# A change to a kernel

A Trainium2 kernel in raw Bass. Each change is traced through the code before it is run; then its result is given, and at the end why.

## The inputs

The reference program's inputs, by name, type and shape:

~~~text
L0_attn_hidden_states: float32 [2, 1024, 512]
L0_attn_Wq: float32 [512, 1024]
L0_attn_Wk: float32 [512, 1024]
L0_attn_Wv: float32 [512, 2048]
L0_attn_Wg: float32 [512, 2048]
L0_attn_Ws: float32 [512, 1024]
L0_attn_Wo: float32 [2048, 512]
L0_attn_g_norm_weight: float32 [128]
L0_ffn_w_router: float32 [2, 512]
L0_ffn_w_fc: float32 [2, 2048, 512]
L0_ffn_w_proj: float32 [2, 512, 2048]
~~~

## The kernel

This version passes the check below. Parts that the changes do not touch are left out, as marked.

~~~python
from contextlib import ExitStack
import concourse.bass as bass
from concourse import mybir
F32 = mybir.dt.float32
F32R = mybir.dt.float32r
I32 = mybir.dt.int32
ALU = mybir.AluOpType
ACT = mybir.ActivationFunctionType
AX = mybir.AxisListType
P = 128
BATCH, SEQ, D = 2, 1024, 512
TOK = BATCH * SEQ
TILES = TOK // P
KC = D // P
EPS = 1e-5
EXPERTS, HIDDEN = 2, 2048
HT = HIDDEN // P
GROUP = 512
GROUPS = TOK // GROUP
SLOTS = GROUPS + 1
BLOCK = GROUP // 2
BLOCKS = TOK // BLOCK
GT = GROUP // P
RT = 4
RING = 4
GATHERS = 6
AHEAD = 2
assert HT % RING == 0 and HT == TILES
HEADS, DK, DV, M = 16, 64, 128, 64
PAIRS = HEADS // 2
CHUNK = P
UNIT = 512
UC = UNIT // CHUNK
UNITS = TOK // UNIT
HALVES = SEQ // UNIT
CLAMP = 32.0
QKS = KC * 3 * P
VG = KC * 4 * P
WO = 2 * D
PIECE = 1024
PIECES = [(0, QKS // 2), (QKS // 2, QKS // 2), (QKS, PIECE), (QKS + PIECE, PIECE), (QKS + VG, WO)]
def phase_constants(nc, top):
    c = {}
    c["ident"] = top.enter_context(nc.sbuf_tensor("ident", [P, P], F32))
    c["causal"] = top.enter_context(nc.sbuf_tensor("causal", [P, P], F32))
    c["ones"] = top.enter_context(nc.sbuf_tensor("ones", [P, P], F32))
    c["later"] = top.enter_context(nc.sbuf_tensor("later", [P, P], F32))
    c["minus_half"] = top.enter_context(nc.sbuf_tensor("minus_half", [P, TILES], F32))
    const_set = top.enter_context(nc.semaphore("const_set"))
    const_done = top.enter_context(nc.semaphore("const_done"))
    with nc.Block() as block:
        @block.gpsimd
        def _(pool):
            pool.memset(c["ident"][:], 0.0).then_inc(const_set, 1)
            pool.memset(c["causal"][:], 1.0).then_inc(const_set, 1)
            pool.memset(c["later"][:], 1.0).then_inc(const_set, 1)
            pool.memset(c["ones"][:], 1.0)
            pool.memset(c["minus_half"][:], -0.5)
            pool.wait_ge(const_set, 3)
            pool.affine_select(out=c["ident"][:], in_=c["ident"][:], compare_op=ALU.not_equal, fill=1.0,
                               base=0, pattern=[[-1, P]], channel_multiplier=1).then_inc(const_done, 1)
            pool.affine_select(out=c["causal"][:], in_=c["causal"][:], compare_op=ALU.is_ge, fill=0.0,
                               base=0, pattern=[[1, P]], channel_multiplier=-1).then_inc(const_done, 1)
            pool.affine_select(out=c["later"][:], in_=c["later"][:], compare_op=ALU.is_gt, fill=0.0,
                               base=0, pattern=[[-1, P]], channel_multiplier=1).then_inc(const_done, 1)
            pool.wait_ge(const_done, 3)
    return c
def phase_feed_forward(nc, top, tag, c, x_in, router, wff, watt, xres, norms, aw, half_weight, gather_row, slot_table, sorted_rows, slot_rows,
                       sorted_marks=None, y_out=None):
    with ExitStack() as ctx:
        sb = lambda n, s, d=F32: ctx.enter_context(nc.sbuf_tensor(tag + n, s, d))
        sem = lambda n: top.enter_context(nc.semaphore(tag + n))
        wdiff = norms["wdiff"]
        rows = sb("rt_router", [P, EXPERTS, D]) if x_in is not None else None
        stats = sb("rt_stats", [P, TILES, 6])
        mv, vare, nmean, rstd, shift = (norms[n] for n in ("mv", "vare", "nmean", "rstd", "shift"))
        gap = sb("rt_gap", [P, TILES])
        is1 = sb("rt_is1", [P, TILES])
        mag = sb("rt_mag", [P, TILES])
        em = sb("rt_em", [P, TILES])
        cum = sb("rt_cum", [P, TILES])
        zero = sb("rt_zero", [P, TILES])
        tok_i = sb("rt_tok_i", [P, TILES], I32)
        tok = sb("rt_tok", [P, TILES])
        rest = sb("rt_rest", [P, TILES])
        base = sb("rt_base", [P, TILES])
        behind = sb("rt_behind", [P, TILES])
        pos = sb("rt_pos", [P, TILES])
        row_i = sb("rt_row_i", [P, TILES], I32)
# ... lines 90 to 94 left out
        table = sb("rt_table", [P, 2, 8])
        in_loaded = [sem(f"rt_in_loaded{i}") for i in range(TILES // RT)] if x_in is not None else []
        iota_done = sem("rt_iota")
        if x_in is not None:
            r_loaded, var_ready, rstd_done, shift_done = sem("rt_r_loaded"), sem("rt_var_ready"), sem("rt_rstd_done"), sem("rt_shift_done")
        xn_done = sem("rt_xn_done")
        mag_done = sem("rt_mag_done")
        em_done = sem("rt_em_done")
        is1_done = sem("rt_is1_done")
        rank_mm = sem("rt_rank_mm")
        rows_ready = sem("rt_rows_ready")
        scattered = sem("rt_scattered")
        table_ready = sem("rt_table_ready")
        dve_step = sem("rt_dve_step")
        stage = sb("ff_stage", [P, RING, 2 * D])
        w_hi = sb("ff_w_hi", [P, RING, 2 * D], F32R)
        w_lo = sb("ff_w_lo", [P, RING, 2 * D], F32R)
        xg = sb("ff_xg", [P, GT, D])
        xT_hi = sb("ff_xT_hi", [P, KC, GROUP], F32R)
        xT_lo = sb("ff_xT_lo", [P, KC, GROUP], F32R)
        square = sb("ff_square", [P, 2, GROUP])
        factor = sb("ff_factor", [P, 2, GROUP])
        a = sb("ff_a", [P, 2, GROUP])
        a_hi = sb("ff_a_hi", [P, RING, GROUP], F32R)
        a_lo = sb("ff_a_lo", [P, RING, GROUP], F32R)
        y = sb("ff_y", [P, GT, D])
        xn_rest = sb("ff_xn_rest", [P, TILES - 2 * GT - 2, D])
        ps_y = [ctx.enter_context(nc.psum_tensor(f"{tag}ff_ps_y{t}", [P, D], F32)) for t in range(GT)]
        ps_h = [ctx.enter_context(nc.psum_tensor(f"{tag}ff_ps_h{t}", [P, GROUP], F32)) for t in range(2)]
        ps_x = [ctx.enter_context(nc.psum_tensor(f"{tag}ff_ps_x{t}", [P, GROUP], F32)) for t in range(2)]
        ps_later, ps_total = ps_y[0][:, 0:TILES], ps_y[0][:, TILES:2 * TILES]
        w_loaded = [sem(f"ff_w_loaded{r}") for r in range(RING)]
        x_loaded = sem("ff_x_loaded")
        w_hi_done = sem("ff_w_hi_done")
        w_lo_done = sem("ff_w_lo_done")
        x_turned = sem("ff_x_turned")
        x_hi_done = sem("ff_x_hi_done")
        x_lo_done = sem("ff_x_lo_done")
        up_done = sem("ff_up_done")
        square_done = sem("ff_square_done")
        factor_done = sem("ff_factor_done")
        a_done = sem("ff_a_done")
        a_hi_done = sem("ff_a_hi_done")
        a_lo_done = sem("ff_a_lo_done")
        down_done = sem("ff_down_done")
        y_act = sem("ff_y_act")
        y_dve = sem("ff_y_dve")
        y_stored = sem("ff_y_stored")
        y_free = sem("ff_y_free")
        if y_out is not None:
            marks = sb("rt_marks", [P, TILES, 2])
            late = sb("ff_late", [P, BLOCK // P, 2])
            late_i = sb("ff_late_i", [P, BLOCK // P], I32)
            ring = [xn_rest[:, n, :] for n in range(GATHERS)]
            loaded = [sem(f"ff_loaded{n}") for n in range(GATHERS)]
            marks_ready, marked, late_loaded, late_known = sem("rt_marks_ready"), sem("rt_marked"), sem("ff_late_loaded"), sem("ff_late_known")
            added, stored = sem("ff_added"), sem("ff_stored")
            back_loaded, back_added, back_stored = sem("ff_back_loaded"), sem("ff_back_added"), sem("ff_back_stored")
        block = ctx.enter_context(nc.Block())
        steps = range(TILES // RT)
        tiles = lambda g: slice(g * RT, (g + 1) * RT)
        piece_step = HT // (len(PIECES) - 1)
        takes_piece = lambda j, t: x_in is not None and isinstance(j, int) and j == GROUPS - 1 and t % piece_step == 0
        def normed(i):
            for room in (xg, y, a):
                if i < room.shape[1]:
                    return room[:, i, :]
                i -= room.shape[1]
            return xn_rest[:, i, :]
        def all_slots(engine, slot_body):
            with engine.Fori(0, GROUPS - 1) as j:
                slot_body(j, GROUP, GROUP)
            slot_body(GROUPS - 1, GROUP, BLOCK)
            slot_body(GROUPS, BLOCK, 0)
        @block.sync
        def _(sp):
            if x_in is not None:
                for g in steps:
                    sp.dma_start(xres[:, tiles(g), :], x_in.rearrange("(i p) d -> p i d", p=P)[:, tiles(g), :]).then_inc(in_loaded[g], 16)
                    if g == 0:
                        sp.dma_start(rows[:, :, :], router.rearrange("e d -> (e d)").partition_broadcast(P).rearrange("p (e d) -> p e d", e=EXPERTS)).then_inc(r_loaded, 16)
            def load_w(tile0, t):
                sp.dma_start(stage[:, t % RING, :], wff[bass.ds(tile0 + t % HT, 1), :, :].rearrange("a p n -> (a p) n")).then_inc(w_loaded[t % RING], 16)
            sp.wait_ge(table_ready, 1)
            first = sp.value_load(slot_table[0:1, 0, 0:1], min_val=0, max_val=HT)
            for t in range(AHEAD):
                load_w(first, t)
            sp.wait_ge(scattered, 16 * TILES)
            sp.dma_start(xg[:, :, :], sorted_rows[0:GROUP, :].rearrange("(i p) d -> p i d", p=P)).then_inc(x_loaded, 16)
            for t in range(AHEAD, RING):
                load_w(first, t)
            def slot_body(j, width, after):
                tile0 = sp.value_load(slot_table[0:1, 0, bass.ds(j, 1)], min_val=0, max_val=HT)
                if after:
                    tile0_next = sp.value_load(slot_table[0:1, 0, bass.ds(j + 1, 1)], min_val=0, max_val=HT)
                for t in range(RING, HT + RING):
                    if after and t == 2 * RING:
                        sp.wait_ge(x_turned, j * KC + KC)
                        if after == GROUP:
                            row = (j + 1) * GROUP
                        else:
                            row = sp.value_load(slot_table[0:1, 1, GROUPS:SLOTS], min_val=0, max_val=TOK - BLOCK)
                        sp.dma_start(xg[:, 0:after // P, :], sorted_rows[bass.ds(row, after), :].rearrange("(i p) d -> p i d", p=P)).then_inc(x_loaded, 16)
                        if y_out is not None and after == BLOCK:
                            sp.wait_ge(marked, 16 * TILES)
                            sp.dma_start(late[:, :, :], sorted_marks[bass.ds(row, BLOCK), :].rearrange("(i p) c -> p i c", p=P)).then_inc(late_loaded, 16)
                    if takes_piece(j, t):
                        piece = t // piece_step - 1
                        col, width_p = PIECES[piece]
                        if piece > 0:
                            sp.wait_ge(aw["piece_lo"], piece + 1)
                        sp.dma_start(aw["stage"][:, 0:width_p], watt[0, :, col:col + width_p]).then_inc(aw["piece_loaded"], 16)
                    if after or t < HT:
                        sp.wait_ge(w_hi_done, j * HT + t + 1)
                        sp.wait_ge(w_lo_done, j * HT + t + 1)
                        load_w(tile0 if t < HT else tile0_next, t)
            all_slots(sp, slot_body)
            if y_out is not None:
                for i in range(TILES):
                    sp.wait_ge(added, i + 1)
                    sp.dma_start(y_out[i * P:(i + 1) * P, :], xres[:, i, :]).then_inc(stored, 16)
                sp.wait_ge(stored, 16 * TILES)
        @block.gpsimd
        def _(pool):
            pool.iota(tok_i[:], pattern=[[P, TILES]], base=0, channel_multiplier=1).then_inc(iota_done, 1)
            pool.iota(slot_i[:], pattern=[[1, BLOCKS]], base=0, channel_multiplier=0).then_inc(iota_done, 1)
            def norm(g):
                pool.wait_ge(var_ready, g + 1)
                pool.tensor_tensor(rstd[:, tiles(g)], vare[:, tiles(g)], c["minus_half"][:, tiles(g)], ALU.pow).then_inc(rstd_done, 1)
                pool.wait_ge(rstd_done, g + 1)
                pool.tensor_tensor(shift[:, tiles(g)], nmean[:, tiles(g)], rstd[:, tiles(g)], ALU.mult).then_inc(shift_done, 1)
            def scatter(g):
                pool.wait_ge(rows_ready, g + 1)
                for i in range(g * RT, (g + 1) * RT):
                    pool.indirect_dma_start(out=sorted_rows, out_offset=bass.IndirectOffsetOnAxis(ap=row_i[:, i:i + 1], axis=0),
                                            in_=normed(i), in_offset=None).then_inc(scattered, 16)
            if x_in is not None:
                norm(0)
            for g in steps:
                if x_in is not None and g + 1 in steps:
                    norm(g + 1)
                scatter(g)
            if y_out is not None:
                pool.wait_ge(marks_ready, 1)
                for i in range(TILES):
                    pool.indirect_dma_start(out=sorted_marks, out_offset=bass.IndirectOffsetOnAxis(ap=row_i[:, i:i + 1], axis=0),
                                            in_=marks[:, i, :], in_offset=None).then_inc(marked, 16)
            def finish():
                pool.wait_ge(scattered, 16 * TILES)
                for i in range(TILES):
                    if i >= GATHERS:
                        pool.wait_ge(added, i - GATHERS + 1)
                    pool.indirect_dma_start(out=ring[i % GATHERS], out_offset=None, in_=slot_rows,
                                            in_offset=bass.IndirectOffsetOnAxis(ap=gather_row[:, i:i + 1], axis=0)).then_inc(loaded[i % GATHERS], 16)
                pool.wait_ge(late_known, 1)
                pool.wait_ge(stored, 16 * TILES)
                for i in range(BLOCK // P):
                    pool.indirect_dma_start(out=y[:, i, :], out_offset=None, in_=y_out,
                                            in_offset=bass.IndirectOffsetOnAxis(ap=late_i[:, i:i + 1], axis=0)).then_inc(back_loaded, 16)
                for i in range(BLOCK // P):
                    pool.wait_ge(back_added, i + 1)
                    pool.indirect_dma_start(out=y_out, out_offset=bass.IndirectOffsetOnAxis(ap=late_i[:, i:i + 1], axis=0),
                                            in_=y[:, i, :], in_offset=None).then_inc(back_stored, 16)
                pool.wait_ge(back_stored, 16 * (BLOCK // P))
            def slot_body(j, width, after):
                if y_out is not None and not after:
                    finish()
                    return
                for t in range(HT):
                    if takes_piece(j, t):
                        piece = t // piece_step
                        col, width_p = PIECES[piece]
                        pool.wait_ge(aw["piece_hi"], piece + 1)
                        pool.tensor_tensor(aw["lo"][:, col:col + width_p], aw["stage"][:, 0:width_p],
                                           aw["hi"][:, col:col + width_p].bitcast(F32), ALU.subtract).then_inc(aw["piece_lo"], 1)
                pool.wait_ge(y_act, j * 2 + width // P // 2 + 1)
                pool.wait_ge(y_dve, j * 2 + width // P // 2 + 1)
# ... lines 272 to 274 left out
            pool.sem_inc(y_free, 1)
            if x_in is not None:
                pool.sem_inc(aw["piece_lo"], 1)
            all_slots(pool, slot_body)
            pool.wait_ge(scattered, 16 * TILES)
        @block.scalar
        def _(act):
            for g in steps:
                if x_in is not None:
                    act.wait_ge(shift_done, g + 1)
                for i in range(g * RT, (g + 1) * RT):
                    act.activation(normed(i), xres[:, i, :], ACT.Identity, bias=shift[:, i:i + 1],
                                   scale=rstd[:, i:i + 1]).then_inc(xn_done, 1)
            act.wait_ge(mag_done, 1)
            act.activation(em[:], mag[:], ACT.Exp, scale=-1.0).then_inc(em_done, 1)
            def split_w(j, t):
                act.wait_ge(w_loaded[t % RING], (j * (HT // RING) + t // RING + 1) * 16)
                act.wait_ge(down_done, j * HT + t + 1)
                act.activation(w_hi[:, t % RING, :], stage[:, t % RING, :], ACT.Copy).then_inc(w_hi_done, 1)
            def split_x(j, width, k0, k1):
                for k in range(k0, k1):
                    act.wait_ge(x_turned, j * KC + k + 1)
                    act.activation(xT_hi[:, k, 0:width], ps_x[k % 2][:, 0:width], ACT.Copy).then_inc(x_hi_done, 1)
            act.sem_inc(w_hi_done, RING)
            act.sem_inc(y_act, 1)
            act.sem_inc(square_done, 2)
            act.wait_ge(down_done, RING)
            for t in range(AHEAD):
                split_w(0, t)
            split_x(0, GROUP, 0, KC)
            def slot_body(j, width, after):
                for t in range(HT):
                    if t == 0:
                        split_w(j, AHEAD)
                    act.wait_ge(up_done, j * HT + t + 1)
                    act.activation(square[:, t % 2, 0:width], ps_h[t % 2][:, 0:width], ACT.Square).then_inc(square_done, 1)
                    if 0 < t < HT - AHEAD:
                        split_w(j, t + AHEAD)
                    if after and t == HT - 1:
                        split_x(j + 1, after, 0, 2)
                    act.wait_ge(a_done, j * HT + t + 1)
                    act.activation(a_hi[:, t % RING, 0:width], a[:, t % 2, 0:width], ACT.Copy).then_inc(a_hi_done, 1)
                    if after and t + AHEAD >= HT:
                        split_w(j, t + AHEAD)
                    if takes_piece(j, t - piece_step // 2):
                        piece = t // piece_step
                        col, width_p = PIECES[piece]
                        act.wait_ge(aw["piece_loaded"], (piece + 1) * 16)
                        act.activation(aw["hi"][:, col:col + width_p], aw["stage"][:, 0:width_p], ACT.Copy).then_inc(aw["piece_hi"], 1)
                if after:
                    split_x(j + 1, after, 2, KC)
                elif y_out is not None:
                    return
                act.wait_ge(y_free, j + 1)
                act.wait_ge(down_done, j * HT + HT + RING)
                for i in range(0, width // P, 2):
                    act.activation(y[:, i, :], ps_y[i][:, :], ACT.Copy).then_inc(y_act, 1)
            all_slots(act, slot_body)
        @block.vector
        def _(dve):
            n = [0]
            def step(ins):
                n[0] += 1
                ins.then_inc(dve_step, 1)
                dve.wait_ge(dve_step, n[0])
            def statistics(g):
                dve.wait_ge(in_loaded[g], 16)
                for i in range(g * RT, (g + 1) * RT):
                    last = dve.bn_stats(stats[:, i, :], xres[:, i, :])
                step(last)
                for i in range(g * RT, (g + 1) * RT):
                    last = dve.bn_aggr(mv[:, i, :], stats[:, i, :])
                step(last)
                dve.tensor_scalar(nmean[:, tiles(g)], mv[:, tiles(g), 0], -1.0, None, ALU.mult)
                dve.tensor_scalar(vare[:, tiles(g)], mv[:, tiles(g), 1], EPS, None, ALU.add).then_inc(var_ready, 1)
            def route(g):
                for i in range(g * RT, (g + 1) * RT):
                    dve.wait_ge(xn_done, i + 1)
                    last = dve.tensor_tensor_reduce(out=(square, square, factor, factor)[i % RT][:, i % 2, :], in0=normed(i), in1=wdiff[:], scale=1.0, scalar=0.0,
                                                    op0=ALU.mult, op1=ALU.add, accum_out=gap[:, i:i + 1])
                step(last)
                at = tiles(g)
                dve.tensor_scalar(is1[:, at], gap[:, at], 0.0, None, ALU.is_lt).then_inc(is1_done, 1)
                dve.wait_ge(is1_done, g + 1)
                step(dve.tensor_tensor(base[:, at], is1[:, at], rest[:, at], ALU.mult))
                dve.tensor_tensor(base[:, at], base[:, at], tok[:, at], ALU.add)
                dve.wait_ge(rank_mm, 2 * g + 2)
                step(dve.tensor_tensor_scan(out=cum[:, at], data0=ps_total[:, at], data1=zero[:, at],
                                            initial=cum[:, g * RT - 1:g * RT] if g else 0.0, op0=ALU.add, op1=ALU.add))
                step(dve.tensor_tensor(behind[:, at], ps_later[:, at], cum[:, at], ALU.subtract))
                step(dve.tensor_tensor(pos[:, at], base[:, at], behind[:, at], ALU.add))
                dve.tensor_copy(row_i[:, at], pos[:, at]).then_inc(rows_ready, 1)
            dve.memset(zero[:], 0.0)
            dve.wait_ge(iota_done, 2)
            dve.tensor_copy(slot[:], slot_i[:])
            step(dve.tensor_copy(tok[:], tok_i[:]))
            dve.tensor_scalar(rest[:], tok[:], -1.0, float(TOK), ALU.mult, ALU.add)
            if x_in is not None:
                statistics(0)
                dve.wait_ge(r_loaded, 16)
                step(dve.tensor_tensor(wdiff[:], rows[:, 0, :], rows[:, 1, :], ALU.subtract))
            for g in steps:
                if x_in is not None and g + 1 in steps:
                    statistics(g + 1)
                route(g)
            dve.scalar_tensor_tensor(out=mag[:], in0=gap[:], scalar=-1.0, in1=gap[:], op0=ALU.mult, op1=ALU.max).then_inc(mag_done, 1)
            step(dve.tensor_scalar(border[:, 0:1], cum[:, TILES - 1:TILES], -1.0, float(TOK), ALU.mult, ALU.add))
            dve.tensor_scalar(blocks[:], slot[:], float(BLOCK), border[:, 0:1], ALU.mult, ALU.is_lt)
            step(dve.tensor_scalar(table[:, 1, 0:GROUPS], slot[:, 0:GROUPS], float(GROUP), float(BLOCK), ALU.mult, ALU.add))
            dve.tensor_reduce(border[:, 1:2], blocks[:], op=ALU.add, axis=AX.X)
            step(dve.tensor_scalar(table[:, 0, 0:GROUPS], table[:, 1, 0:GROUPS], border[:, 0:1], None, ALU.is_ge))
            step(dve.tensor_reduce(border[:, 2:3], table[:, 0, 0:GROUPS], op=ALU.add, axis=AX.X))
            step(dve.tensor_scalar(border[:, 2:3], border[:, 2:3], -2.0, float(1 + 2 * GROUPS), ALU.mult, ALU.add))
            step(dve.tensor_tensor(table[:, 0, GROUPS:SLOTS], border[:, 2:3], border[:, 1:2], ALU.subtract))
            dve.tensor_copy(border[:, 5:6], table[:, 0, GROUPS:SLOTS])
            step(dve.tensor_scalar(border[:, 3:4], border[:, 1:2], -1.0, 0.0, ALU.add, ALU.max))
            step(dve.tensor_scalar(table[:, 1, GROUPS:SLOTS], border[:, 3:4], float(BLOCK), None, ALU.mult))
            dve.tensor_copy(slot_table[:, 1, GROUPS:SLOTS], table[:, 1, GROUPS:SLOTS])
            dve.tensor_scalar(slot_table[:, 0, 0:SLOTS], table[:, 0, 0:SLOTS], float(HT), None, ALU.mult).then_inc(table_ready, 1)
            step(dve.tensor_scalar(behind[:], pos[:], table[:, 1, GROUPS:SLOTS], None, ALU.subtract))
            step(dve.tensor_scalar(inside[:], behind[:], 0.0, None, ALU.is_ge))
            step(dve.scalar_tensor_tensor(out=inside[:], in0=behind[:], scalar=float(BLOCK), in1=inside[:], op0=ALU.is_lt, op1=ALU.mult))
            step(dve.scalar_tensor_tensor(out=inside[:], in0=is1[:], scalar=border[:, 5:6], in1=inside[:], op0=ALU.is_equal, op1=ALU.mult))
            if y_out is None:
                step(dve.tensor_scalar(border[:, 4:5], table[:, 1, GROUPS:SLOTS], -1.0, float(TOK), ALU.mult, ALU.add))
                step(dve.scalar_tensor_tensor(out=pos[:], in0=inside[:], scalar=border[:, 4:5], in1=pos[:], op0=ALU.mult, op1=ALU.add))
            dve.tensor_copy(gather_row[:], pos[:])
            dve.wait_ge(em_done, 1)
            step(dve.tensor_scalar(em[:], em[:], 1.0, None, ALU.add))
            step(dve.reciprocal(half_weight[:], em[:]))
            step(dve.tensor_scalar(half_weight[:], half_weight[:], 0.5, None, ALU.mult))
            if y_out is not None:
                dve.tensor_copy(marks[:, :, 0], tok[:])
                step(dve.tensor_tensor(marks[:, :, 1], half_weight[:], inside[:], ALU.mult))
                dve.tensor_tensor(half_weight[:], half_weight[:], marks[:, :, 1], ALU.subtract).then_inc(marks_ready, 1)
            def split_w(j, t):
                dve.wait_ge(w_hi_done, j * HT + t + 1 + RING)
                dve.tensor_tensor(w_lo[:, t % RING, :], stage[:, t % RING, :], w_hi[:, t % RING, :].bitcast(F32),
                                  ALU.subtract).then_inc(w_lo_done, 1)
            def split_x(j, width, k0, k1):
                for k in range(k0, k1):
                    dve.wait_ge(x_hi_done, j * KC + k + 1)
                    dve.tensor_tensor(xT_lo[:, k, 0:width], ps_x[k % 2][:, 0:width], xT_hi[:, k, 0:width].bitcast(F32),
                                      ALU.subtract).then_inc(x_lo_done, 1)
            dve.sem_inc(w_lo_done, RING)
            dve.sem_inc(y_dve, 1)
            dve.sem_inc(factor_done, 2)
# ... lines 422 to 425 left out
            def add_row(i):
                dve.wait_ge(loaded[i % GATHERS], 16 * (i // GATHERS + 1))
                dve.scalar_tensor_tensor(out=xres[:, i, :], in0=ring[i % GATHERS], scalar=half_weight[:, i:i + 1],
                                         in1=xres[:, i, :], op0=ALU.mult, op1=ALU.add).then_inc(added, 1)
            def slot_body(j, width, after):
                finishes = y_out is not None and not after
                if finishes:
                    dve.wait_ge(late_loaded, 16)
                    dve.tensor_copy(late_i[:, :], late[:, :, 0]).then_inc(late_known, 1)
                for t in range(HT):
# ... lines 436 to 442 left out
                        late_tiles = t - (HT - behind_by)
                        for i in (t - behind_by,) if late_tiles < 0 else (HT - 2 * behind_by + 2 * late_tiles, HT - 2 * behind_by + 2 * late_tiles + 1):
                            add_row(i)
                    if 0 < t < HT - AHEAD:
                        split_w(j, t + AHEAD)
                    if after and t == HT - 1:
                        split_x(j + 1, after, 0, 2)
                    dve.wait_ge(a_hi_done, j * HT + t + 1)
                    dve.tensor_tensor(a_lo[:, t % RING, 0:width], a[:, t % 2, 0:width], a_hi[:, t % RING, 0:width].bitcast(F32),
                                      ALU.subtract).then_inc(a_lo_done, 1)
                    if after and t + AHEAD >= HT:
                        split_w(j, t + AHEAD)
                if after:
                    split_x(j + 1, after, 2, KC)
                if finishes:
                    dve.wait_ge(back_loaded, 16 * (BLOCK // P))
                    dve.wait_ge(down_done, j * HT + HT + RING)
                    for i in range(BLOCK // P):
                        dve.scalar_tensor_tensor(out=y[:, i, :], in0=ps_y[i][:, :], scalar=late[:, i, 1:2], in1=y[:, i, :],
                                                 op0=ALU.mult, op1=ALU.add).then_inc(back_added, 1)
                    return
                dve.wait_ge(y_free, j + 1)
                dve.wait_ge(down_done, j * HT + HT + RING)
                for i in range(1, width // P, 2):
                    dve.tensor_copy(y[:, i, :], ps_y[i][:, :]).then_inc(y_dve, 1)
            all_slots(dve, slot_body)
        @block.tensor
        def _(pe):
            for g in steps:
                pe.wait_ge(is1_done, g + 1)
                pe.matmul(ps_later[:, tiles(g)], c["later"][:], is1[:, tiles(g)], start=True, stop=True).then_inc(rank_mm, 1)
                pe.matmul(ps_total[:, tiles(g)], c["ones"][:], is1[:, tiles(g)], start=True, stop=True).then_inc(rank_mm, 1)
            def turn_x(j, width, k0, k1, first=False):
                if k0 == 0:
                    pe.wait_ge(x_loaded, j * 16 + 16)
                for k in range(k0, k1):
                    if not first or k >= 2:
                        pe.wait_ge(x_lo_done, j * KC + k - 1)
                    for i in range(width // P):
                        last = pe.transpose(ps_x[k % 2][:, i * P:(i + 1) * P], xg[:, i, k * P:(k + 1) * P], c["ident"][:])
                    last.then_inc(x_turned, 1)
            pe.sem_inc(down_done, RING)
            turn_x(0, GROUP, 0, KC, first=True)
            def slot_body(j, width, after):
                def up(t):
                    r = t % RING
                    pe.wait_ge(w_lo_done, j * HT + t + 1 + RING)
                    pe.wait_ge(square_done, j * HT + t + 1)
                    pe.wait_ge(factor_done, j * HT + t + 1)
                    parts = ((w_lo, xT_hi), (w_hi, xT_lo), (w_hi, xT_hi))
                    for k in range(KC):
                        if t == 0:
                            pe.wait_ge(x_lo_done, j * KC + k + 1)
                        for n, (w, x) in enumerate(parts):
                            last = pe.matmul(ps_h[t % 2][:, 0:width], w[:, r, k * P:(k + 1) * P], x[:, k, 0:width],
                                             start=(k == 0 and n == 0), stop=(k == KC - 1 and n == 2))
                    last.then_inc(up_done, 1)
                def down(t):
                    r = t % RING
                    pe.wait_ge(a_lo_done, j * HT + t + 1)
                    if t == 0:
                        pe.wait_ge(y_act, j * 2 + 1)
                        pe.wait_ge(y_dve, j * 2 + 1)
                    for i in range(width // P):
                        for n, (x, w) in enumerate(((a_lo, w_hi), (a_hi, w_lo), (a_hi, w_hi))):
                            last = pe.matmul(ps_y[i][:, :], x[:, r, i * P:(i + 1) * P], w[:, r, D:2 * D],
                                             start=(t == 0 and n == 0), stop=(t == HT - 1 and n == 2))
                    last.then_inc(down_done, 1)
                for t in range(AHEAD):
                    up(t)
                for t in range(HT):
                    if t + AHEAD < HT:
                        up(t + AHEAD)
                    if after and t == HT - 4:
                        turn_x(j + 1, after, 0, 2)
                    if after and t == HT - 1:
                        turn_x(j + 1, after, 2, KC)
                    down(t)
            all_slots(pe, slot_body)
HK_STEPS = [UC if k % HALVES == 0 else UC - 1 for k in range(UNITS)]
HK_AT = [sum(HK_STEPS[:k]) for k in range(UNITS + 1)]
def phase_attention(nc, top, c, watt, gnorm, slot_rows, gather_row, half_weight, xres, norms, aw):
    with ExitStack() as ctx:
        sb = lambda n, s, d=F32: ctx.enter_context(nc.sbuf_tensor(n, s, d))
        sem = lambda n: top.enter_context(nc.semaphore(n))
# ... lines 528 to 555 left out
        PJ = [ctx.enter_context(nc.psum_tensor(f"at_pj{b}", [P, 512], F32)) for b in range(2)]
        R = [ctx.enter_context(nc.psum_tensor(f"at_r{b}", [P, 512], F32)) for b in range(6)]
# ... lines 558 to 562 left out
        x_hi, x_lo = sem("at_x_hi"), sem("at_x_lo")
        assert len(ring) == GATHERS == len(R) and len(xn) == UC
        gn_loaded = sem("at_gn_loaded")
        piece_loaded, piece_hi, piece_lo = aw["piece_loaded"], aw["piece_hi"], aw["piece_lo"]
# ... lines 567 to 569 left out
        bn_done, mv_done, var_ready, rstd_done = sem("at_bn_done"), sem("at_mv_done"), sem("at_var_ready"), sem("at_rstd_done")
        tiles = lambda m: slice(m * UC, (m + 1) * UC)
        q_mm, k_mm, s_mm, vg_mm = sem("at_q_mm"), sem("at_k_mm"), sem("at_s_mm"), sem("at_vg_mm")
        q_out, k_out, s_clipped, e_done, z_done = sem("at_q_out"), sem("at_k_out"), sem("at_s_clipped"), sem("at_e_done"), sem("at_z_done")
# ... lines 574 to 589 left out
        NP = len(PIECES)
# ... lines 591 to 593 left out
        def count(i, k, per, done):
            return i * (UNITS * per) + (k * per + done + 1)
        @block.sync
        def _(sp):
            sp.dma_start(gn[:, :], gnorm).then_inc(gn_loaded, 16)
            def load(i, n, pair, piece):
                col, width = PIECES[piece]
                sp.wait_ge(piece_lo, i * NP + n + 4 + 1)
                sp.dma_start(stage[:, 0:width], watt[bass.ds(pair, 1), :, col:col + width].rearrange("a p n -> (a p) n")).then_inc(piece_loaded, 16)
            with sp.Fori(0, PAIRS - 1) as i:
                load(i, 0, i, 4)
                for n in range(4):
                    load(i, n + 1, i + 1, n)
            load(PAIRS - 1, 0, PAIRS - 1, 4)
        @block.gpsimd
        def _(pool):
            pool.sem_inc(coef_done, 1)
            def lo_piece(n, piece):
                col, width = PIECES[piece]
                pool.wait_ge(piece_hi, n + 1)
                pool.tensor_tensor(w_lo[:, col:col + width], stage[:, 0:width], w_hi[:, col:col + width].bitcast(F32),
                                   ALU.subtract).then_inc(piece_lo, 1)
            def gather(m):
                for t in range(m * UC, (m + 1) * UC):
                    if t >= GATHERS:
                        pool.wait_ge(row_added, t - GATHERS + 1)
                    pool.indirect_dma_start(out=ring[t % GATHERS], out_offset=None, in_=slot_rows,
                                            in_offset=bass.IndirectOffsetOnAxis(ap=gather_row[:, t:t + 1], axis=0)).then_inc(loaded[t % GATHERS], 16)
            gather(0)
            for m in range(UNITS):
                if m + 1 < UNITS:
                    gather(m + 1)
                pool.wait_ge(var_ready, m + 1)
                pool.tensor_tensor(rstd[:, tiles(m)], vare[:, tiles(m)], c["minus_half"][:, tiles(m)], ALU.pow).then_inc(rstd_done, 1)
                pool.wait_ge(rstd_done, m + 1)
                pool.tensor_tensor(shift[:, tiles(m)], nmean[:, tiles(m)], rstd[:, tiles(m)], ALU.mult).then_inc(shift_done, 1)
            pool.wait_ge(gn_loaded, 16)
            def pair(i, last):
                def norm(k):
                    for h in range(2):
                        cols = slice(h * UC, (h + 1) * UC)
                        pool.wait_ge(ms_done, count(i, k, 2, h + 1))
                        pool.tensor_tensor(coef[:, cols], ms[:, cols], c["minus_half"][:, cols], ALU.pow).then_inc(coef_done, 1)
                pool.wait_ge(piece_loaded, i * (NP * 16) + 5 * 16)
                pool.tensor_tensor(stage[:, 0:WO], stage[:, 0:WO], gn[:, 0:1].to_broadcast([P, WO]), ALU.mult).then_inc(piece_scaled, 1)
                lo_piece(i * NP + 4, 4)
                def next_norm(k):
                    pool.wait_ge(var_ready, UNITS + k + 1)
                    pool.tensor_tensor(rstd[:, tiles(k)], vare[:, tiles(k)], c["minus_half"][:, tiles(k)], ALU.pow).then_inc(rstd_done, 1)
                    pool.wait_ge(rstd_done, UNITS + k + 1)
                    pool.tensor_tensor(shift[:, tiles(k)], nmean[:, tiles(k)], rstd[:, tiles(k)], ALU.mult)
                for k in range(UNITS):
                    if k >= 2 and not last:
                        for n in ((0,), (1, 2, 3))[k - 2]:
                            lo_piece(i * NP + 5 + n, n)
                    norm(k)
                    if last:
                        next_norm(k)
            with pool.Fori(0, PAIRS - 1) as i:
                pair(i, False)
            pair(PAIRS - 1, True)
        @block.scalar
        def _(act):
            for s in (q_out, e_done, v_out, tanh_done, en_out, pv_done, p_out, squared, u_hi):
                act.sem_inc(s, 1)
            def hi_piece(n, piece):
                col, width = PIECES[piece]
                act.wait_ge(piece_scaled if piece == 4 else piece_loaded, n)
                act.activation(w_hi[:, col:col + width], stage[:, 0:width], ACT.Copy).then_inc(piece_hi, 1)
            def q_scale(i, k):
                act.wait_ge(q_mm, count(i, k, 1, 0))
                act.activation(qT[:, k % 2, :], PJ[(7 * k) % 2][:, :], ACT.Copy, scale=float(DK) ** -0.5).then_inc(q_out, 1)
            def e_exp(i, k):
                act.wait_ge(s_clipped, count(i, k, 1, 1))
                act.activation(eT[:, k % 2, :], eT[:, k % 2, :], ACT.Exp).then_inc(e_done, 1)
            def vg_read(i, k, t):
                bank = PJ[(7 * k + 3 + t) % 2]
                act.wait_ge(vg_mm, count(i, k, UC, t))
                act.activation(v[:, k % 2, t, :], bank[:, 0:2 * DV], ACT.Copy).then_inc(v_out, 1)
                act.activation(gate[:, k % 2, t, :], bank[:, 2 * DV:4 * DV], ACT.Tanh, scale=0.5).then_inc(tanh_done, 1)
            def norm_and_split(m):
                act.wait_ge(shift_done, m + 1)
                if m > 0:
                    act.wait_ge(x_turned, m * KC)
                for n in range(UC):
                    t = m * UC + n
                    act.activation(xn[n], xres[:, t, :], ACT.Identity, bias=shift[:, t:t + 1], scale=rstd[:, t:t + 1]).then_inc(xn_done, 1)
                for kk in range(KC):
                    act.wait_ge(x_turned, m * KC + kk + 1)
                    act.activation(xT_hi[:, kk, m * UNIT:(m + 1) * UNIT], R[(m * KC + kk) % GATHERS][:, :], ACT.Copy).then_inc(x_hi, 1)
# ... lines 684 to 693 left out
            def pair(i, last):
                for k in range(UNITS):
                    more = not last or k < UNITS - 1
                    act.wait_ge(e_tr, count(i, k, 1, 0))
                    act.activation(en[:, :, :], R[0][:, :].rearrange("p (a b) -> p a b", a=UC), ACT.Copy).then_inc(en_out, 1)
# ... lines 699 to 735 left out
        def _(dve):
# ... lines 737 to 740 left out
            def k_copy(i, k):
                dve.wait_ge(k_mm, count(i, k, 1, 0))
                dve.tensor_copy(kT[:, :], PJ[(7 * k + 1) % 2][:, :]).then_inc(k_out, 1)
            def s_clip(i, k):
                dve.wait_ge(s_mm, count(i, k, 1, 0))
                dve.tensor_scalar(eT[:, k % 2, :], PJ[(7 * k + 2) % 2][:, :], CLAMP, -CLAMP, ALU.min, ALU.max).then_inc(s_clipped, 1)
            def z_scan(i, k):
                dve.wait_ge(e_done, count(i, k, 1, 1))
                first = k % HALVES == 0
                if not first:
                    dve.wait_ge(z_kept, i * (UNITS // HALVES) + k // HALVES + 1)
                dve.tensor_tensor_scan(out=zT[:, :], data0=eT[:, k % 2, :], data1=eT[:, k % 2, :],
                                       initial=0.0 if first else zlast[:, 0:1], op0=ALU.add, op1=ALU.bypass).then_inc(z_done, 1)
                if first:
                    dve.wait_ge(z_done, count(i, k, 1, 1))
                    dve.tensor_copy(zlast[:, :], zT[:, UNIT - 1:UNIT]).then_inc(z_kept, 1)
            def gate_make(i, k, t):
                dve.wait_ge(tanh_done, count(i, k, UC, t + 1))
                dve.scalar_tensor_tensor(out=gate[:, k % 2, t, :], in0=gate[:, k % 2, t, :], scalar=1.0,
                                         in1=PJ[(7 * k + 3 + t) % 2][:, 2 * DV:4 * DV], op0=ALU.add, op1=ALU.mult).then_inc(gate_done, 1)
            def add_rows(m):
                for t in range(m * UC, (m + 1) * UC + 1):
                    if t < (m + 1) * UC:
                        dve.wait_ge(loaded[t % GATHERS], 16 * (t // GATHERS + 1))
                        dve.scalar_tensor_tensor(out=xres[:, t, :], in0=ring[t % GATHERS], scalar=half_weight[:, t:t + 1],
                                                 in1=xres[:, t, :], op0=ALU.mult, op1=ALU.add).then_inc(row_added, 1)
                    if t > m * UC:
                        dve.wait_ge(row_added, t)
# ... lines 769 to 775 left out
                dve.tensor_scalar(nmean[:, tiles(m)], mv[:, tiles(m), 0], -1.0, None, ALU.mult)
                dve.tensor_scalar(vare[:, tiles(m)], mv[:, tiles(m), 1], EPS, None, ALU.add).then_inc(var_ready, 1)
            def split_lo(m):
                for kk in range(KC):
                    dve.wait_ge(x_hi, m * KC + kk + 1)
                    dve.tensor_tensor(xT_lo[:, kk, m * UNIT:(m + 1) * UNIT], R[(m * KC + kk) % GATHERS][:, :],
                                      xT_hi[:, kk, m * UNIT:(m + 1) * UNIT].bitcast(F32), ALU.subtract).then_inc(x_lo, 1)
            add_rows(0)
            add_rows(1)
# ... lines 785 to 797 left out
            def pair(i, last_pair):
                for k in range(UNITS):
# ... lines 800 to 831 left out
                    dve.wait_ge(highest_done, count(i, k, 1, 1))
                    dve.tensor_tensor(by_head(ok), by_head(ok), spread(highest), ALU.subtract).then_inc(ok_shifted, 1)
                    dve.wait_ge(pv_done, count(i, k, 1, 1))
                    dve.tensor_tensor(ok[:, :, :], pv[:, :, :], rz[:, :, :], ALU.mult).then_inc(pz_done, 1)
                    if more:
                        s_clip(i, k + 1)
                    dve.tensor_reduce(den[:, :], pv[:, :, :].rearrange("p a (h m) -> p h a m", h=2), op=ALU.add, axis=AX.X).then_inc(den_done, 1)
                    if more:
                        gate_make(i, k + 1, 0)
# ... lines 841 to 862 left out
                    for b in range(2):
                        cols = slice(4 * b, 4 * b + 4)
                        dve.wait_ge(squared, count(i, k, 2, b + 1))
                        dve.tensor_reduce(ss[:, cols], u[:, b, :, :], op=ALU.add, axis=AX.X).then_inc(ss_done, 1)
                        dve.wait_ge(ss_done, count(i, k, 2, b + 1))
                        dve.scalar_tensor_tensor(out=ms[:, cols], in0=ss[:, cols], scalar=4.0 / DV, in1=ms[:, cols], op0=ALU.mult, op1=ALU.add).then_inc(ms_done, 1)
                    dve.wait_ge(coef_done, count(i, k, 2, 2))
                    for b in range(2):
# ... lines 871 to 874 left out
                    for b in range(2):
# ... lines 876 to 878 left out
                        dve.tensor_tensor(uT_lo[:, b, :, :].rearrange("p h t -> p (h t)"), R[2 + b][:, :],
                                          uT_hi[:, b, :, :].rearrange("p h t -> p (h t)").bitcast(F32), ALU.subtract).then_inc(u_lo, 1)
                    if more:
                        gate_make(i, k + 1, 3)
                    for cc in range(UC):
                        dve.wait_ge(wo_mm, count(i, k, UC, cc + 1))
                        dve.tensor_tensor(xres[:, k * UC + cc, :], R[4 + cc % 2][:, :], xres[:, k * UC + cc, :], ALU.add).then_inc(added, 1)
                        if last_pair:
                            dve.wait_ge(added, count(i, k, UC, cc + 1))
                            last = dve.bn_stats(bn[:, k * UC + cc, :], xres[:, k * UC + cc, :])
                    if last_pair:
# ... lines 890 to 895 left out
                        dve.tensor_scalar(nmean[:, tiles(k)], mv[:, tiles(k), 0], -1.0, None, ALU.mult)
                        dve.tensor_scalar(vare[:, tiles(k)], mv[:, tiles(k), 1], EPS, None, ALU.add).then_inc(var_ready, 1)
            with dve.Fori(0, PAIRS - 1) as i:
                pair(i, False)
# ... lines 900 to 903 left out
            def turned(i, k, part, done):
                tok = slice((k % UNITS) * UNIT, (k % UNITS + 1) * UNIT)
                for kk in range(KC):
                    for n, (w, x) in enumerate(parts):
                        last = pe.matmul(PJ[(7 * k + part) % 2][:, :], wq(w, kk, part), x[:, kk, tok],
                                         start=(kk == 0 and n == 0), stop=(kk == KC - 1 and n == 2))
                last.then_inc(done, 1)
            def project_q(i, k):
                pe.wait_ge(gate_done, count(i, k, UC, -1))
                turned(i, k, 0, q_mm)
            def project_k(i, k):
                pe.wait_ge(gate_done, count(i, k, UC, 0))
                turned(i, k, 1, k_mm)
            def project_s(i, k):
                pe.wait_ge(q_out, count(i, k, 1, 1))
                turned(i, k, 2, s_mm)
# ... lines 920 to 933 left out
            def turn(m):
                pe.wait_ge(xn_done, (m + 1) * UC)
                for kk in range(KC):
                    n = m * KC + kk
                    if n >= GATHERS:
                        pe.wait_ge(x_lo, n - GATHERS + 1)
                    for t in range(UC):
                        last = pe.transpose(R[n % GATHERS][:, t * P:(t + 1) * P], xn[t][:, kk * P:(kk + 1) * P], c["ident"][:])
                    last.then_inc(x_turned, 1)
# ... lines 943 to 957 left out
            def turn_ek(i, k):
                pe.wait_ge(e_done, count(i, k, 1, 1))
                for cc in range(UC):
                    last = pe.transpose(R[0][:, chunk(cc)], eT[:, k % 2, chunk(cc)], c["ident"][:])
                last.then_inc(e_tr, 1)
                pe.wait_ge(k_out, count(i, k, 1, 1))
                for cc in range(UC):
                    last = pe.transpose(R[1][:, chunk(cc)], kT[:, chunk(cc)], c["ident"][:])
                last.then_inc(k_tr, 1)
# ... lines 967 to 1067 left out
def macaron(nc, x, wff, router, watt, gnorm, out):
    sorted_rows = nc.dram_tensor("sorted_rows", [TOK, D], F32, kind="Internal").ap()
    sorted_marks = nc.dram_tensor("sorted_marks", [TOK, 2], F32, kind="Internal").ap()
    slot_rows = nc.dram_tensor("slot_rows", [TOK + BLOCK, D], F32, kind="Internal").ap()
    with ExitStack() as top:
        sb = lambda n, s, d=F32: top.enter_context(nc.sbuf_tensor(n, s, d))
# ... lines 1074 to 1081 left out
        for n in ("piece_loaded", "piece_hi", "piece_lo"):
            aw[n] = top.enter_context(nc.semaphore("at_" + n))
        half_weight = sb("half_weight", [P, TILES])
        gather_row = sb("gather_row", [P, TILES], I32)
        slot_table = sb("slot_table", [P, 2, 8], I32)
        def feed_forward(tag, x_in, *to_out):
            phase_feed_forward(nc, top, tag, c, x_in, router, wff, watt, xres, norms, aw, half_weight, gather_row, slot_table,
                               sorted_rows, slot_rows, *to_out)
# ... lines 1090 to 1092 left out
def kernel(**inputs):
# ... lines 1094 to 1100 left out
    def pair_columns(w, width):
        return w.reshape(KC, P, PAIRS, 2 * width).transpose(2, 1, 0, 3)
# ... lines 1103 to 1114 left out
    args = [nc.dram_tensor(n, a.shape, mybir.dt.from_np(a.dtype), kind="ExternalInput").ap() for n, a in arrays.items()]
    out = nc.dram_tensor("out", [TOK, D], F32, kind="ExternalOutput").ap()
# ... lines 1117 to 1120 left out
~~~

## The check

Each version is built for the chip and then run in the instruction-level simulator with its race detector on. The run must end, and the outputs must be finite and agree with the reference within bounds. A version can fail by a data race, a semaphore race, a deadlock, NaN or inf, wrong values, a read of memory that it has not written, or a refusal by the build. The simulator fills memory that was never written with NaN and refuses most reads of bytes that still belong to an earlier tile.

## Change 1, to the kernel above

~~~diff
--- before.py
+++ after.py
@@ -230,9 +230,10 @@
                                             in_=normed(i), in_offset=None).then_inc(scattered, 16)
             if x_in is not None:
                 norm(0)
+                norm(1)
             for g in steps:
-                if x_in is not None and g + 1 in steps:
-                    norm(g + 1)
+                if x_in is not None and g + 2 in steps:
+                    norm(g + 2)
                 scatter(g)
             if y_out is not None:
                 pool.wait_ge(marks_ready, 1)
@@ -357,7 +358,9 @@
                 dve.tensor_scalar(is1[:, at], gap[:, at], 0.0, None, ALU.is_lt).then_inc(is1_done, 1)
                 dve.wait_ge(is1_done, g + 1)
                 step(dve.tensor_tensor(base[:, at], is1[:, at], rest[:, at], ALU.mult))
-                dve.tensor_tensor(base[:, at], base[:, at], tok[:, at], ALU.add)
+                step(dve.tensor_tensor(base[:, at], base[:, at], tok[:, at], ALU.add))
+            def place(g):
+                at = tiles(g)
                 dve.wait_ge(rank_mm, 2 * g + 2)
                 step(dve.tensor_tensor_scan(out=cum[:, at], data0=ps_total[:, at], data1=zero[:, at],
                                             initial=cum[:, g * RT - 1:g * RT] if g else 0.0, op0=ALU.add, op1=ALU.add))
@@ -373,10 +376,17 @@
                 statistics(0)
                 dve.wait_ge(r_loaded, 16)
                 step(dve.tensor_tensor(wdiff[:], rows[:, 0, :], rows[:, 1, :], ALU.subtract))
+                statistics(1)
+            unplaced = []
             for g in steps:
-                if x_in is not None and g + 1 in steps:
-                    statistics(g + 1)
                 route(g)
+                unplaced.append(g)
+                if x_in is not None and g + 2 in steps:
+                    statistics(g + 2)
+                    place(unplaced.pop(0))
+                elif len(unplaced) > 1:
+                    place(unplaced.pop(0))
+            place(unplaced.pop(0))
             dve.scalar_tensor_tensor(out=mag[:], in0=gap[:], scalar=-1.0, in1=gap[:], op0=ALU.mult, op1=ALU.max).then_inc(mag_done, 1)
             step(dve.tensor_scalar(border[:, 0:1], cum[:, TILES - 1:TILES], -1.0, float(TOK), ALU.mult, ALU.add))
             dve.tensor_scalar(blocks[:], slot[:], float(BLOCK), border[:, 0:1], ALU.mult, ALU.is_lt)
~~~

### Trace

1. The hunks, in the diff's order.
 - Hunk 1, GPSIMD block: `norm(1)` is added before the loop, and the loop now calls `norm(g + 2)` under `g + 2 in steps`. It touches `vare`, `nmean`, `rstd`, `shift`, and the semaphores `var_ready`, `rstd_done`, `shift_done`.
 - Hunk 2, vector block: `route(g)` now ends after the second write of `base`, which is wrapped in `step`. The rest becomes `place(g)`: the wait on `rank_mm`, the reads of `ps_total` and `ps_later` in `ps_y[0]`, and the writes of `cum`, `behind`, `pos`, `row_i`, with `rows_ready`.
 - Hunk 3, vector block: `statistics(1)` moves before the loop, `statistics(g + 2)` follows `route(g)`, and `place` runs through the list `unplaced`.

2. The DVE order, unrolled. `TILES // RT` = 16 // 4 = 4, so `steps` is 0..3.
 - With `x_in` given: statistics 0, wdiff, statistics 1. g=0: route 0, statistics 2, place 0. g=1: route 1, statistics 3, place 1. g=2: route 2; 4 is not in `steps` and `len(unplaced)` is 1, so nothing is placed. g=3: route 3, the list is [2, 3], place 2. After the loop: place 3.
 - With `x_in` None: route 0, route 1, place 0, route 2, place 1, route 3, place 2, then place 3.
 - Every group is placed once, in ascending order, and the list ends empty.

3. Can hunk 1 deadlock? GPSIMD runs norm 0, norm 1, norm 2, scatter 0, norm 3, scatter 1, scatter 2, scatter 3. Norm 0 and norm 1 need `var_ready` 1 and 2, both given before route 0. Norm 2 needs 3, given by statistics 2 after route 0. Route 0 needs `xn_done` 1..4, and ACT gives those after `shift_done` 1 from norm 0. Scatter 0 needs `rows_ready` 1, from place 0, which follows statistics 2 and needs `rank_mm` 2. PE gives that after `is1_done` 1. Norm 3 needs statistics 3, which comes after route 1; route 1 needs `shift_done` 2 from norm 1, issued before any scatter. Routes 2 and 3 need `shift_done` 3 and 4, and norm 3 waits only on scatter 0 being issued. No cycle closes.

4. Do the counts still name the right events? `var_ready` rises once per `statistics` in the order 0..3, `rows_ready` once per `place` in order, `is1_done` once per `route` in order. `rstd_done` and `shift_done` rise in the order of norm, which is still 0..3. Each has one incrementing engine and monotone waits, so no wait is met by a foreign increment.

5. Are the SBUF reads in `place` ordered after their writers? `pos` reads `base`; its last write is now inside `step`, so DVE waits for it before going on. The scan reads `cum[:, g * RT - 1:g * RT]`, written by the previous `place` under `step`; place 2 uses column 7 from place 1, and place 3 uses column 11 from place 2. `behind` and `pos` stay stepped. The closing read `cum[:, TILES - 1:TILES]` follows the stepped scan of place 3. These close.

6. Does the early `statistics` overwrite anything still in use? Each group has its own columns of `stats`, `mv`, `nmean`, `vare`. Norm g reads the columns of g alone. ACT reads `xres` and `shift` by tile, and DVE only reads `xres` here. The scratch outputs in `square` and `factor` are rewritten by each route on one engine, with steps between routes. Nothing new appears.

7. PSUM: what kept PE and DVE apart on `ps_y[0]`? Both `ps_later = ps_y[0][:, 0:TILES]` and `ps_total = ps_y[0][:, TILES:2 * TILES]` lie in one tensor of 128 × 512 fp32, 2 KiB per partition, so one bank over all four quadrants. PE does, per group, `pe.wait_ge(is1_done, g + 1)` and two matmuls, each raising `rank_mm`. It has no other wait in that loop, so `is1_done` alone holds back the writes for group g.
 Before the change, DVE raised `is1_done` for g+1 only after the stepped reads of group g's `ps_total` and `ps_later`. That program order plus `step` was the ordering of PE's next writes against DVE's reads.

8. Does that hold after the change, trip by trip, with `x_in`? Place 0 comes before route 1, so `is1_done` 2 follows the reads of group 0. The same goes for place 1 before route 2. Then route 2 raises `is1_done` to 3 and PE writes columns 8:12 and 24:28, with `rank_mm` 5 and 6. Route 3 follows with no `place` between and raises `is1_done` to 4. PE is now free to run `pe.matmul(ps_later[:, 12:16], ...)` and `pe.matmul(ps_total[:, 12:16], ...)`.
 Meanwhile DVE does its two `base` steps and then place 2: `dve.wait_ge(rank_mm, 6)`. That value was reached by group 2's matmuls and does not cover group 3's, which bring 7 and 8. The scan reads `data0=ps_total[:, 8:12]`, and the next instruction reads `ps_later[:, 8:12]`, while PE may be writing the same bank.

9. Could another line order them? Place 2 would have to wait for `rank_mm` 8, or PE would have to wait for place 2; neither wait exists. The two `base` steps are only elapsed time on DVE, with no semaphore from PE. Do the disjoint columns save it? The Trainium skill's PSUM page says that a TensorE write and a VectorE read in one bank × quadrant at once is a collision even at disjoint columns, and that guarding must be by bank × quadrant rather than by address. So the columns do not close it.

10. Are the values at risk apart from that? Each matmul has `start=True`. By the same page, that clears the bits of the bank, not the data, and every group overwrites its own columns and accumulates nothing. The unread group 2 columns keep their numbers. The bytes themselves would be right without a collision, so the fault is the missing order.

11. The second feed-forward, `x_in` None, is more exposed. Route 1 precedes place 0, so `is1_done` 2 releases group 1's matmuls while place 0 waits only for `rank_mm` 2. The same pattern recurs for pairs (2, place 1) and (3, place 2). In execution order the first exposure remains route 3 against place 2 in the first feed-forward.

12. Operand legality: no instruction form is new; only grouping and one `step` are. No buffer grows. The parts left out of `slot_body` and the attention phase come later and do not decide this.

13. Weighing: the semaphore chains, SBUF dependencies and counts all close. What stays open is PE writing bank `ps_y[0]` for group 3 beside DVE reading it for group 2, with no edge between them on any schedule. The forecast is a race report of the PSUM bank kind. The remaining chance of a pass lies in a detector that compares only bytes, since the columns are disjoint.

Verdict before the run: it fails with a data race (chance of passing: 17 in 100).

### Result

The version failed with a data race.

~~~text
PsumBankConflict: PSUM bank conflict (core 0): DVE READ(first_ff_ps_y0) and the earlier PE WRITE(first_ff_ps_y0) both use PSUM bank 0, partitions 0-31, and nothing orders them: the earlier instruction is PE instruction #8 and engine DVE is only synchronized with PE instructions through #6.
Prior Instruction I-1946 :  PE Matmult out=[dt.float32@first_ff_ps_y0_set+28:[[512, 128], [1, 4]]] in=[dt.float32@first_rt_is1_set+12:[[16, 128], [1, 4]], dt.float32@ones_set:[[128, 128], [1, 128]]] start_tensor_calc=True stop_tensor_calc=True tile_size=(128, 128) tile_position=(0, 0)  update:S[first_rt_rank_mm]++1
Current Instruction I-1389 : DVE TensorScalarPtr wait:S[first_rt_rank_mm]>=6 out=[dt.float32@first_rt_cum_set+8:[[16, 128], [1, 4]]] in=[dt.float32@first_ff_ps_y0_set+24:[[512, 128], [1, 4]], dt.float32@first_rt_cum_set+7:[[16, 128], [1, 1]], dt.float32@first_rt_zero_set+8:[[16, 128], [1, 4]]] op0=AluOpType.add reverse0=False op1=AluOpType.add reverse1=False apply_transpose=False is_tensor_scalar_addr=False is_scalar_tensor_tensor=True is_tensor_tensor_scan=True negate_second_output=False  update:S[first_rt_dve_step]++1
~~~

## Trying a fix

Step 8 found it: PE's write at column 28, `ps_total` of group 3, is instruction 8, while place 2's wait `rank_mm>=6` covers PE only through 6. Alternating groups between two banks keeps `place` late; step 11's pairs are mended too.

~~~diff
--- before.py
+++ after.py
@@ -123,5 +123,6 @@
         ps_h = [ctx.enter_context(nc.psum_tensor(f"{tag}ff_ps_h{t}", [P, GROUP], F32)) for t in range(2)]
         ps_x = [ctx.enter_context(nc.psum_tensor(f"{tag}ff_ps_x{t}", [P, GROUP], F32)) for t in range(2)]
-        ps_later, ps_total = ps_y[0][:, 0:TILES], ps_y[0][:, TILES:2 * TILES]
+        ps_later = [ps_y[b][:, 0:TILES] for b in range(2)]
+        ps_total = [ps_y[b][:, TILES:2 * TILES] for b in range(2)]
         w_loaded = [sem(f"ff_w_loaded{r}") for r in range(RING)]
         x_loaded = sem("ff_x_loaded")
@@ -363,7 +364,7 @@
                 at = tiles(g)
                 dve.wait_ge(rank_mm, 2 * g + 2)
-                step(dve.tensor_tensor_scan(out=cum[:, at], data0=ps_total[:, at], data1=zero[:, at],
+                step(dve.tensor_tensor_scan(out=cum[:, at], data0=ps_total[g % 2][:, at], data1=zero[:, at],
                                             initial=cum[:, g * RT - 1:g * RT] if g else 0.0, op0=ALU.add, op1=ALU.add))
-                step(dve.tensor_tensor(behind[:, at], ps_later[:, at], cum[:, at], ALU.subtract))
+                step(dve.tensor_tensor(behind[:, at], ps_later[g % 2][:, at], cum[:, at], ALU.subtract))
                 step(dve.tensor_tensor(pos[:, at], base[:, at], behind[:, at], ALU.add))
                 dve.tensor_copy(row_i[:, at], pos[:, at]).then_inc(rows_ready, 1)
@@ -481,6 +482,6 @@
             for g in steps:
                 pe.wait_ge(is1_done, g + 1)
-                pe.matmul(ps_later[:, tiles(g)], c["later"][:], is1[:, tiles(g)], start=True, stop=True).then_inc(rank_mm, 1)
-                pe.matmul(ps_total[:, tiles(g)], c["ones"][:], is1[:, tiles(g)], start=True, stop=True).then_inc(rank_mm, 1)
+                pe.matmul(ps_later[g % 2][:, tiles(g)], c["later"][:], is1[:, tiles(g)], start=True, stop=True).then_inc(rank_mm, 1)
+                pe.matmul(ps_total[g % 2][:, tiles(g)], c["ones"][:], is1[:, tiles(g)], start=True, stop=True).then_inc(rank_mm, 1)
             def turn_x(j, width, k0, k1, first=False):
                 if k0 == 0:
~~~

Group g+1 now writes the other bank while `place(g)` reads. Group g+2 returns to the bank only after `is1_done` g+3, which follows the stepped reads of `place(g)` in both feed-forwards. `ps_y[1]` already exists, so no space is added; its later use by `down` follows the scatters through `x_loaded`. Counts stay unchanged. The remaining risk is a fault that rests on left-out lines; a pass is likely. Chance of passing: 93 in 100.

The patched version passed the check.

The pass confirms the cure: matmuls for group g+1 write the other bank, and `place(g)` still runs late, so no part of the change is given up. The pass covers the four edits only together, and the patched version was not run on a chip. The two banks allow a lag of one group: a `place(g)` moved after `route(g + 2)` would meet the same fault again.

## Why change 1 failed

The rule that decides the case, on the Trainium skill's page "PSUM — Partial Sum Buffer", is that PE and DVE accesses to one bank × quadrant need an order between them, whatever the columns. Before the change, `route(g)` made its stepped reads of the bank before the next `is1_done`. On a chip an overlapping access raises `PSUM_COLLISION` and mostly gives the reader wrong data, so a chip is exposed too.

The trace in hindsight. Steps 7 to 9 decided it: they name the bank, the unordered matmuls and the wait that falls short. Step 3 is false in one place: "norm 3 waits only on scatter 0 being issued". `norm(3)` also waits for `var_ready` 4, from `statistics(3)`, and for `rstd_done` 4; the no-deadlock finding stands. Step 13's doubt about a detector that compares only bytes is settled: the check goes by bank and partitions. Step 11's exposure in the `x_in` None branch follows from the printed order, but the failing run stopped before it. The patched version does not have it: neighbouring groups sit in different banks, and `place(g)` precedes `route(g + 2)` in that branch too.

To carry over. When a change delays one engine's PSUM reads past the semaphore increment that releases the matmul engine's next writes, check whether those writes share a bank and a 32-partition quadrant with the reads, and whether any wait orders the two, even if the columns differ.
